# Reordering of the FFN phase's Vector and Tensor engine loops, with the statistics and quantisation-scale helpers split in two

A Trainium2 kernel in raw Bass, reviewed for correctness before it was run.

## The reference

~~~python
import numpy as np
import jax
import jax.numpy as jnp
def _softmax(x, axis=-1):
    return jax.nn.softmax(x, axis=axis)
def _gelu(x):
    return jax.nn.gelu(x, approximate=True)
def _silu(x):
    return jax.nn.silu(x)
def _sigmoid(x):
    return jax.nn.sigmoid(x)
def _layernorm(x, axis=-1, eps=1e-05):
    m = jnp.mean(x, axis=axis, keepdims=True)
    v = jnp.var(x, axis=axis, keepdims=True)
    return (x - m) / jnp.sqrt(v + eps)
def _scatter_add(tgt, idx, src, axis=0):
    return tgt.at[idx].add(src)
def _segment_sum(src, seg, n):
    return jax.ops.segment_sum(src, seg, n)
kernel_name = 'mk_perceiver_d1_seqx_r4_3a2d67'
def setup_inputs(seed: int=0):
    np.random.seed(seed)
    _w = jnp.asarray
    def _rec_inputs():
        import jax
        import jax.numpy as jnp
        _rk = jax.random.key(seed)
        x = -0.0002928 + 1 * jax.random.normal(jax.random.fold_in(_rk, 1), (64, 64, 256), jnp.float32)
        _lenS = 64 - jax.random.randint(jax.random.fold_in(_rk, 7), (64,), 0, max(1, 64 // 4) + 1, jnp.int32)
        _lenS2 = 256 - jax.random.randint(jax.random.fold_in(_rk, 8), (64,), 0, max(1, 256 // 4) + 1, jnp.int32)
        _ctx_1024P = jax.random.normal(jax.random.fold_in(_rk, 11), (64, 16, 256), jnp.float32)
        _ctx_1024c = jax.random.dirichlet(jax.random.fold_in(_rk, 511), 0.3 * jnp.ones((16,), jnp.float32), (64, 256))
        _ctx_1024t = jnp.einsum('bsk,bkd->bsd', _ctx_1024c, _ctx_1024P)
        _ctx_1024t = _ctx_1024t * jax.lax.rsqrt(jnp.mean(jnp.square(_ctx_1024t)) + 1e-12) * 0.953939
        ctx_1024 = -1.39393e-06 + 0.999914 * (_ctx_1024t + 0.3 * jax.random.normal(jax.random.fold_in(_rk, 611), (64, 256, 256), jnp.float32))
        return (x, ctx_1024)
    x, ctx_1024 = _rec_inputs()
    def _L0_xattn_setup():
        import jax, jax.numpy as jnp
        import numpy as np
        D_MODEL = 256
        N_HEADS = 16
        D_KEYS = D_MODEL // N_HEADS
        key = jax.random.key(seed)
        ks = jax.random.split(key, 11)
        B, L, S = (2, 512, 512)
        inp = {'queries': jax.random.normal(ks[0], (B, L, D_MODEL), dtype=jnp.float32), 'keys': jax.random.normal(ks[1], (B, S, D_MODEL), dtype=jnp.float32), 'values': jax.random.normal(ks[2], (B, S, D_MODEL), dtype=jnp.float32), 'Wq': jax.random.normal(ks[3], (D_MODEL, D_MODEL), dtype=jnp.float32) / np.sqrt(D_MODEL), 'bq': jax.random.normal(ks[4], (D_MODEL,), dtype=jnp.float32) / np.sqrt(D_MODEL), 'Wk': jax.random.normal(ks[5], (D_MODEL, D_MODEL), dtype=jnp.float32) / np.sqrt(D_MODEL), 'bk': jax.random.normal(ks[6], (D_MODEL,), dtype=jnp.float32) / np.sqrt(D_MODEL), 'Wv': jax.random.normal(ks[7], (D_MODEL, D_MODEL), dtype=jnp.float32) / np.sqrt(D_MODEL), 'bv': jax.random.normal(ks[8], (D_MODEL,), dtype=jnp.float32) / np.sqrt(D_MODEL), 'Wo': jax.random.normal(ks[9], (D_MODEL, D_MODEL), dtype=jnp.float32) / np.sqrt(D_MODEL), 'bo': jax.random.normal(ks[10], (D_MODEL,), dtype=jnp.float32) / np.sqrt(D_MODEL)}
        return inp
    _L0_xattn_all = _L0_xattn_setup()
    _L0_xattn_in = {k: v for k, v in _L0_xattn_all.items() if k in ('Wq', 'bq', 'Wk', 'bk', 'Wv', 'bv', 'Wo', 'bo')}
    del _L0_xattn_all
    def _L0_attn_setup():
        import jax, jax.numpy as jnp
        import numpy as np
        D_MODEL = 256
        N_HEADS = 16
        D_HEAD = D_MODEL // N_HEADS
        key = jax.random.key(seed)
        ks = jax.random.split(key, 5)
        s = 0.02
        return {'x': jax.random.normal(ks[0], (4, 512, D_MODEL), dtype=jnp.float32), 'w_qkv': jax.random.normal(ks[1], (D_MODEL, 3 * D_MODEL), dtype=jnp.float32) * s, 'b_qkv': jnp.zeros((3 * D_MODEL,), dtype=jnp.float32), 'w_out': jax.random.normal(ks[2], (D_MODEL, D_MODEL), dtype=jnp.float32) * s, 'b_out': jnp.zeros((D_MODEL,), dtype=jnp.float32)}
    _L0_attn_all = _L0_attn_setup()
    _L0_attn_in = {k: v for k, v in _L0_attn_all.items() if k in ('w_qkv', 'b_qkv', 'w_out', 'b_out')}
    del _L0_attn_all
    def _L0_ffn_setup():
        import jax, jax.numpy as jnp
        import numpy as np
        HIDDEN = 256
        INNER = 1024
        def _weight_quant(w):
            scale = 1.0 / jnp.clip(jnp.mean(jnp.abs(w)), 1e-05)
            wq = jnp.clip(jnp.round(w * scale), -1.0, 1.0) / scale
            return w + jax.lax.stop_gradient(wq - w)
        def _act_quant(x):
            scale = 127.0 / jnp.clip(jnp.max(jnp.abs(x), axis=-1, keepdims=True), 1e-05)
            xq = jnp.clip(jnp.round(x * scale), -128.0, 127.0) / scale
            return x + jax.lax.stop_gradient(xq - x)
        def _bitlinear(x, w):
            return jnp.einsum('bsi,oi->bso', _act_quant(x), _weight_quant(w))
        key = jax.random.key(seed)
        k0, k1, k2, k3 = jax.random.split(key, 4)
        x = jax.random.normal(k0, (4, 512, HIDDEN), dtype=jnp.float32)
        w_gate = jax.random.normal(k1, (INNER, HIDDEN), dtype=jnp.float32) / np.sqrt(HIDDEN)
        w_up = jax.random.normal(k2, (INNER, HIDDEN), dtype=jnp.float32) / np.sqrt(HIDDEN)
        w_down = jax.random.normal(k3, (HIDDEN, INNER), dtype=jnp.float32) / np.sqrt(INNER)
        return {'x': x, 'w_gate': w_gate, 'w_up': w_up, 'w_down': w_down}
    _L0_ffn_all = _L0_ffn_setup()
    _L0_ffn_in = {k: v for k, v in _L0_ffn_all.items() if k in ('w_gate', 'w_up', 'w_down')}
    del _L0_ffn_all
    return {'x': x, 'ctx_1024': ctx_1024, 'L0_xattn_Wq': _L0_xattn_in['Wq'], 'L0_xattn_bq': _L0_xattn_in['bq'], 'L0_xattn_Wk': _L0_xattn_in['Wk'], 'L0_xattn_bk': _L0_xattn_in['bk'], 'L0_xattn_Wv': _L0_xattn_in['Wv'], 'L0_xattn_bv': _L0_xattn_in['bv'], 'L0_xattn_Wo': _L0_xattn_in['Wo'], 'L0_xattn_bo': _L0_xattn_in['bo'], 'L0_attn_w_qkv': _L0_attn_in['w_qkv'], 'L0_attn_b_qkv': _L0_attn_in['b_qkv'], 'L0_attn_w_out': _L0_attn_in['w_out'], 'L0_attn_b_out': _L0_attn_in['b_out'], 'L0_ffn_w_gate': _L0_ffn_in['w_gate'], 'L0_ffn_w_up': _L0_ffn_in['w_up'], 'L0_ffn_w_down': _L0_ffn_in['w_down']}
def reference(x, ctx_1024, L0_xattn_Wq, L0_xattn_bq, L0_xattn_Wk, L0_xattn_bk, L0_xattn_Wv, L0_xattn_bv, L0_xattn_Wo, L0_xattn_bo, L0_attn_w_qkv, L0_attn_b_qkv, L0_attn_w_out, L0_attn_b_out, L0_ffn_w_gate, L0_ffn_w_up, L0_ffn_w_down):
    import jax
    import jax.numpy as jnp
    def _L0_xattn_ref(queries, keys, values, Wq, bq, Wk, bk, Wv, bv, Wo, bo):
        import jax, jax.numpy as jnp
        import numpy as np
        D_MODEL = 256
        N_HEADS = 16
        D_KEYS = D_MODEL // N_HEADS
        B, L, _ = queries.shape
        S = keys.shape[1]
        H, E = (N_HEADS, D_KEYS)
        scale = E ** (-0.5)
        q = (queries @ Wq.T + bq).reshape(B, L, H, E)
        k = (keys @ Wk.T + bk).reshape(B, S, H, E)
        v = (values @ Wv.T + bv).reshape(B, S, H, E)
        scores = jnp.einsum('blhe,bshe->bhls', q, k)
        attn = jax.nn.softmax(scores * scale, axis=-1)
        out = jnp.einsum('bhls,bshe->blhe', attn, v).reshape(B, L, H * E)
        return out @ Wo.T + bo
    def _L0_attn_ref(x, w_qkv, b_qkv, w_out, b_out):
        import jax, jax.numpy as jnp
        import numpy as np
        D_MODEL = 256
        N_HEADS = 16
        D_HEAD = D_MODEL // N_HEADS
        B, T, C = x.shape
        qkv = x @ w_qkv + b_qkv
        q, k, v = jnp.split(qkv, 3, axis=-1)
        def heads(t):
            return t.reshape(B, T, N_HEADS, D_HEAD).transpose(0, 2, 1, 3)
        q, k, v = (heads(q), heads(k), heads(v))
        att = jnp.einsum('bhqd,bhkd->bhqk', q, k) / jnp.sqrt(jnp.float32(D_HEAD))
        causal = jnp.tril(jnp.ones((T, T), dtype=bool))
        att = jnp.where(causal, att, -jnp.inf)
        att = jax.nn.softmax(att, axis=-1)
        y = jnp.einsum('bhqk,bhkd->bhqd', att, v)
        y = y.transpose(0, 2, 1, 3).reshape(B, T, C)
        return y @ w_out + b_out
    def _L0_ffn_ref(x, w_gate, w_up, w_down):
        import jax, jax.numpy as jnp
        import numpy as np
        HIDDEN = 256
        INNER = 1024
        def _weight_quant(w):
            scale = 1.0 / jnp.clip(jnp.mean(jnp.abs(w)), 1e-05)
            wq = jnp.clip(jnp.round(w * scale), -1.0, 1.0) / scale
            return w + jax.lax.stop_gradient(wq - w)
        def _act_quant(x):
            scale = 127.0 / jnp.clip(jnp.max(jnp.abs(x), axis=-1, keepdims=True), 1e-05)
            xq = jnp.clip(jnp.round(x * scale), -128.0, 127.0) / scale
            return x + jax.lax.stop_gradient(xq - x)
        def _bitlinear(x, w):
            return jnp.einsum('bsi,oi->bso', _act_quant(x), _weight_quant(w))
        gate = jax.nn.silu(_bitlinear(x, w_gate))
        up = _bitlinear(x, w_up)
        return _bitlinear(gate * up, w_down)
    x = x + _L0_xattn_ref(_layernorm(x, axis=-1), ctx_1024, ctx_1024, L0_xattn_Wq, L0_xattn_bq, L0_xattn_Wk, L0_xattn_bk, L0_xattn_Wv, L0_xattn_bv, L0_xattn_Wo, L0_xattn_bo)
    x = x + _L0_attn_ref(_layernorm(x, axis=-1), L0_attn_w_qkv, L0_attn_b_qkv, L0_attn_w_out, L0_attn_b_out)
    x = x + _L0_ffn_ref(_layernorm(x, axis=-1), L0_ffn_w_gate, L0_ffn_w_up, L0_ffn_w_down)
    return x
_drawn_inputs = setup_inputs
def setup_inputs(seed=0):
    import zlib
    import numpy as np
    out = dict(_drawn_inputs(seed))
    spreads = {'L0_attn_b_qkv': (0.0, 0.287), 'L0_attn_b_out': (0.0, 0.1)}
    factors = {'L0_xattn_bq': 4.361, 'L0_xattn_bk': 8.0}
    for name, (base, spread) in spreads.items():
        noise = np.random.default_rng([zlib.crc32(name.encode()), seed]).standard_normal(out[name].shape)
        drawn = base * np.exp(spread * noise) if base else spread * noise
        out[name] = jnp.asarray(drawn.astype(out[name].dtype))
    for name, factor in factors.items():
        out[name] = (out[name] * factor).astype(out[name].dtype)
    return out
~~~

## The kernel before

This version passed the check below.

Parts that the change does not touch are left out, as marked.

~~~python
import concourse.bass as bass
from concourse import mybir
from contextlib import ExitStack
F32 = mybir.dt.float32
BF16 = mybir.dt.bfloat16
F32R = mybir.dt.float32r
ALU = mybir.AluOpType
ACT = mybir.ActivationFunctionType
AX = mybir.AxisListType
P = 128
L = 64
S = 256
D = 256
H = 16
E = D // H
KT = D // P
PAIRS = H // 2
INNER = 1024
IT = INNER // P
EPS = 1e-5
ROUND = 12582912.0
def block_kernel(nc, x, ctx_t, wq, bq, wk, bk, wv, bv, wo, bo, w_qkv, b_qk, b_v2, w_out, b_out,
                 w_gate, w_up, w_down, ident, q_mask, q_mask8, h_mask, causal, out):
    B = x.shape[0]
    NT = B * L // P
# ... lines 26 to 29 left out
    with ctx:
        def sb(name, shape, dt=F32):
            return ctx.enter_context(nc.sbuf_tensor(name, shape, dt))
        def sem(name):
            return ctx.enter_context(nc.semaphore(name))
        psum = ctx.enter_context(nc.psum_tensor("psum", [P, 8, 512], F32))
# ... lines 36 to 183 left out
        def pe_xt(pe, t):
            pe.wait_ge(xn_done, t + 1)
            if not isinstance(t, int) or t > 1:
                pe.wait_ge(y_ev, t - 1)
            for k in range(KT):
# ... lines 189 to 204 left out
                for n, (w, c) in enumerate(((wkh, ch), (wkh, cl), (wkl, ch))):
                    for k in range(KT):
                        last = nc.tensor.matmul(k_ps[:, m, :], w[:, k, cols], c[s][:, k, :],
                                                start=n + k == 0, stop=n == 2 and k == KT - 1)
            last.then_inc(k_mm, 1)
        def pe_v(pe, t, s):
            b = t * 2 + s
            pe.wait_ge(ch_done, b + 1)
            pe.wait_ge(cl_done, b + 1)
            pe.wait_ge(v_ev, b)
            if not isinstance(t, int) or t > 0:
                pe.wait_ge(r_ev, b - 1)
            for kh in range(2):
                keys = slice(kh * P, (kh + 1) * P)
                for n, (c, w) in enumerate(((ch, wvh), (ch, wvl), (cl, wvh))):
                    for k in range(KT):
                        last = nc.tensor.matmul(v_ps[:, kh, :], c[s][:, k, keys], w[:, k, :],
                                                start=n + k == 0, stop=n == 2 and k == KT - 1)
            last.then_inc(v_mm, 1)
        def pe_scores(pe, t, s):
            b = t * 2 + s
            pe.wait_ge(k_ev, b * 4 + 4)
            pe.wait_ge(kl_ev, b * 4 + 4)
            pe.wait_ge(qbd_done, b * 3 + 3)
            for g in range(4):
                m = g // 2
                if not isinstance(b, int) or b > 0:
                    pe.wait_ge((pt_dve, pt_act)[g % 2], b * 2 + m - 1)
                for u in range(2):
                    heads = slice(2 * u, 2 * u + 2)
                    out_s = sp[g][:, u * S:(u + 1) * S]
                    nc.tensor.matmul(out_s, qbh[s][g % 2][:, m, heads, :].rearrange("p a q -> p (a q)"),
                                     kx[g % 2][:, m, :], start=True, stop=False)
                    last = nc.tensor.matmul(
                        out_s, qbl[s][rows(g), m, heads, :].rearrange("p a q -> p (a q)"),
                        kx[g % 2][rows(g), m, :], start=False, stop=True)
                last.then_inc(s_mm, 1)
        def pe_transpose(pe, t, s):
            b = t * 2 + s
            for g in range(4):
                pe.wait_ge(exp_done, b * 8 + 2 * g + 2)
                for u in range(2):
                    for kh in range(2):
                        c = (2 * u + kh) * P
                        last = nc.tensor.transpose(sp[g][:, c:c + P],
                                                   probs[:, 2 * g + u, kh * P:(kh + 1) * P], id_sb[:])
                last.then_inc(t_mm, 1)
        def pe_r(pe, t, s, last_one=False):
            b = t * 2 + s
            pe.wait_ge(rm_done, b + 1)
            if not last_one:
                pe.wait_ge(v_ev, b + 2)
            for m in range(KT):
                last = nc.tensor.transpose(r_ps[:, m, :], rm[:, m, :], id_sb[:])
            last.then_inc(r_mm, 1)
        def pe_pv(pe, t, s):
            b = t * 2 + s
            pe.wait_ge(v_ev, b + 1)
            pe.wait_ge(o_ev, b)
            for m in range(KT):
                pe.wait_ge(pt_dve, b * 2 + m + 1)
                pe.wait_ge(pt_act, b * 2 + m + 1)
                for kh in range(2):
                    for c in range(4):
                        j = 4 * m + c
                        last = nc.tensor.matmul(op[32 * c:32 * c + 32, m * P:(m + 1) * P],
                                                v_sb[s][:, kh, 32 * j:32 * j + 32],
                                                probsT[:, j, kh, :], start=kh == 0, stop=kh == 1)
            last.then_inc(pv_mm, 1)
        def pe_out(pe, t, last_tile):
            pe.wait_ge(o_ev, t * 2 + 2)
            pe.wait_ge(ql_ev, t * 2 + (2 if last_tile else 4))
            for k in range(KT):
                last = nc.tensor.matmul(y_ps, oT[:, k, :], wo_sb[:, k, :],
                                        start=k == 0, stop=k == KT - 1)
            last.then_inc(y_mm, 1)
        def dve_stats(v, t, src, arrived=None):
            if arrived is not None:
                v.wait_ge(arrived[0], arrived[1])
            v.wait_ge(stats_s[0], t * 3)
            v.wait_ge(xn_s[0], t)
            nc.vector.bn_stats(stat[:], src).then_inc(stats_s[0], 1)
            v.drain()
            nc.vector.bn_aggr(mv[:], stat[:]).then_inc(stats_s[0], 1)
            v.wait_ge(stats_s[0], t * 3 + 2)
            v.wait_ge(rstd_s[0], t)
            nc.vector.tensor_scalar(vare[:], mv[:, 1:2], EPS, None, ALU.add).then_inc(stats_s[0], 1)
        stats_s, xn_s, rstd_s = [stats], [xn_done], [rstd_done]
        def dve_xn(v, t, src, free, per_tile=1):
            v.wait_ge(rstd_s[0], t + 1)
            v.wait_ge(free, t * per_tile)
            nc.vector.tensor_scalar(xn[:], src, mv[:, 0:1], rstd[:, 0:1],
                                    ALU.subtract, ALU.mult).then_inc(xn_s[0], 1)
        def dve_v(v, t, s):
            v.wait_ge(v_mm, t * 2 + s + 1)
            nc.vector.tensor_tensor(v_sb[s][:], v_ps, bv_sb[:].unsqueeze(1).to_broadcast([P, 2, D]),
                                    ALU.add).then_inc(v_ev, 1)
        def dve_k(v, t, s):
            b = t * 2 + s
            for hb in range(2):
                v.wait_ge(k_ev, b * 4 + 2 * hb + 2)
                for m in range(KT):
                    nc.vector.scalar_tensor_tensor(
                        kx[hb][half(1 - hb), m, :], k_ps[half(hb), m, :], bk_sb[half(hb), m:m + 1],
                        kx[hb][half(hb), m, :].bitcast(F32), ALU.add,
                        ALU.subtract).then_inc(kl_ev, 1)
        def dve_q(v, t):
            v.wait_ge(qbd_done, t * 6)
            v.wait_ge(q_ev, t * 2 + 2)
            for m in range(KT):
                nc.vector.scalar_tensor_tensor(ql[:, m, :], q_ps[:, m, :], bq_sb[:, m:m + 1],
                                               qh[:, m, :].bitcast(F32), ALU.add,
                                               ALU.subtract).then_inc(ql_ev, 1)
            for hb in range(2):
                for to in range(2):
                    nc.vector.tensor_copy(qd[hb][half(to)], qh[half(hb)].bitcast(F32))\
                      .then_inc(qd_done, 1)
        def dve_pt(v, t, s, groups=(0, 2)):
            b = t * 2 + s
            for g in groups:
                v.wait_ge(t_mm, b * 4 + g + 1)
                nc.vector.tensor_copy(probsT[:, 2 * g:2 * g + 2, :, :].rearrange("p a b c -> p (a b c)"),
                                      sp[g]).then_inc(pt_dve, 1)
        def dve_inverse(v, t, s):
            b = t * 2 + s
            v.wait_ge(exp_done, b * 8 + 8)
            v.wait_ge(rm_done, b)
            nc.vector.reciprocal(rinv[:], rsum[:]).then_inc(inv_done, 1)
        def dve_o(v, t, s):
            b = t * 2 + s
            v.wait_ge(pv_mm, b + 1)
            v.wait_ge(r_ev, b + 1)
            v.wait_ge(o_ev, b)
            nc.vector.tensor_tensor(o_prod[:], o_ps, r_sb[:], ALU.mult).then_inc(op_done, 1)
            v.wait_ge(op_done, b + 1)
            nc.vector.tensor_tensor(oT[:, :, s * L:(s + 1) * L], o_prod[:, :, 0, :],
                                    o_prod[:, :, 1, :], ALU.add).then_inc(o_ev, 1)
        def dve_y(v, t):
            v.wait_ge(y_mm, t + 1)
            v.wait_ge(xb_done, t + 1)
            r = x_all[:, bass.ds(t, 1), :].rearrange("p a d -> p (a d)")
            nc.vector.tensor_tensor(r, y_ps, r, ALU.add).then_inc(y_ev, 1)
        def dve_max(v, t, s):
            b = t * 2 + s
            for g in range(4):
                v.wait_ge(s_mm, b * 4 + g + 1)
                nc.vector.tensor_reduce(nmax[:, 2 * g:2 * g + 2],
                                        sp[g].rearrange("p (u s) -> p u s", u=2), AX.X, ALU.max,
                                        negate=True).then_inc(max_done, 1)
        def act_xt(a, t):
            a.wait_ge(xt_mm, t + 1)
            nc.scalar.activation(xnT[:], xt_ps, ACT.Copy).then_inc(xt_ev, 1)
        def act_q(a, t):
            a.wait_ge(q_mm, t + 1)
            a.wait_ge(qd_done, t * 4)
            a.wait_ge(ql_ev, t * 2)
            for m in range(KT):
                nc.scalar.activation(qh[:, m, :], q_ps[:, m, :], ACT.Identity,
                                     bias=bq_sb[:, m:m + 1]).then_inc(q_ev, 1)
        def act_c(a, t, s):
            a.wait_ge(c_in[s], (t + 1) * 16)
            if not isinstance(t, int) or t > 0:
                a.wait_ge(v_mm, t * 2 + s - 1)
                a.wait_ge(k_mm, t * 2 + s - 1)
# ... lines 369 to 381 left out
        def act_r(a, t, s):
# ... lines 383 to 385 left out
            nc.scalar.activation(r_sb[:].rearrange("p m h q -> p m (h q)"), r_ps,
                                 ACT.Copy).then_inc(r_ev, 1)
        def act_exp(a, t, s, before=None, q_of=None):
            b = t * 2 + s
            a.wait_ge(inv_done, b)
            for g in range(4):
                if g == 2 and q_of is not None:
                    act_q(a, q_of)
                if g == (2 if s == 0 else 3) and before is not None:
                    act_r(a, *before)
                a.wait_ge(max_done, b * 4 + g + 1)
# ... lines 397 to 409 left out
        def pool_qbd(p, t, s):
            if not isinstance(t, int) or t > 0:
                p.wait_ge(s_mm, t * 8 + 4 * s - 4)
            for q, qb, ready, count in ((qd[0], qbh[s][0], qd_done, 2), (qd[1], qbh[s][1], qd_done, 4),
# ... lines 414 to 432 left out
        with nc.Block() as block:
            @block.sync
            def _(sp_):
                sp_.dma_start(x_sb[:], x_v[0]).then_inc(x_in, 16)
                sp_.dma_start(c_sb[0][:], c_v[0, 0]).then_inc(c_in[0], 16)
                for dst, src in SET1:
                    sp_.dma_start(dst, src).then_inc(w1_in, 16)
                sp_.dma_start(c_sb[1][:], c_v[0, 1]).then_inc(c_in[1], 16)
                for dst, src in SET2:
                    sp_.dma_start(dst, src).then_inc(w2_in, 16)
                for dst, src in SET3:
                    sp_.dma_start(dst, src).then_inc(w3_in, 16)
                with sp_.Fori(0, NT - 1) as t:
                    sp_.wait_ge(xn_done, t + 1)
# ... lines 447 to 490 left out
            def _(v):
                nc.vector.memset(minus_half[:], -0.5).then_inc(const_set, 1)
                nc.vector.memset(ones[:], 1.0).then_inc(const_set, 1)
                nc.vector.memset(v2[:], 0.0).then_inc(const_set, 1)
                dve_stats(v, 0, x_sb[:], (x_in, 16))
                dve_xn(v, 0, x_sb[:], xt_mm)
                v.wait_ge(w1_in, 16 * len(SET1))
# ... lines 498 to 506 left out
                def body(t, first, last):
                    if not first:
                        dve_o(v, t - 1, 1)
                    if not last:
                        dve_stats(v, t + 1, x_sb[:], (x_in, (t + 2) * 16))
                    dve_inverse(v, t, 0)
                    if not last:
# ... lines 514 to 538 left out
            def _(a):
# ... lines 540 to 546 left out
                def body(t, last):
# ... lines 548 to 551 left out
                    if not last:
                        act_c(a, t + 1, 0)
                    act_exp(a, t, 1, (t, 0), None if last else t + 1)
                    if not last:
                        act_k(a, t + 1, 0)
# ... lines 557 to 633 left out
        y2_ps = bank[7][:, 0:D]
        at = lambda t: x_all[:, bass.ds(t, 1), :].rearrange("p a d -> p (a d)")
        wb = [wg_b[:].rearrange("p k n -> p (k n)"), wu_b[:].rearrange("p k n -> p (k n)"),
              wd_b[:].rearrange("p k n -> p (k n)")]
# ... lines 638 to 658 left out
        def dve_wternary(v, i):
# ... lines 660 to 663 left out
            for n in range(2):
                half = slice(n * INNER, (n + 1) * INNER)
                nc.vector.tensor_scalar(wb[i][:, half], w_raw[i][:, half], -ROUND, None,
                                        ALU.add).then_inc(wq_step, 1)
        def pe_xt2(pe, t):
# ... lines 669 to 744 left out
        def dve_y2(v, t):
            v.wait_ge(y2_mm, t + 1)
            v.wait_ge(xb2_done, t + 1)
            nc.vector.tensor_tensor(at(t), y2_ps, at(t), ALU.add).then_inc(y2_ev, 1)
        def dve_v2(v, t, par):
            v.wait_ge(v2_mm, t + 1)
            if not isinstance(t, int) or t > 1:
                v.wait_ge(v2_ev, t * 4 - 4)
            nc.vector.tensor_tensor(v2b[par][:], v2_ps, bv2_sb[:], ALU.add).then_inc(v2b_done, 1)
# ... lines 754 to 756 left out
        def act_qk(a, t, par):
            a.wait_ge(qk_mm, t + 1)
            if not isinstance(t, int) or t > 1:
                a.wait_ge(s2_mm, t - 1)
            for m in range(2 * KT):
# ... lines 762 to 791 left out
        def pool_xb2(p, t):
            p.wait_ge(xn2_done, t + 1)
            nc.gpsimd.tensor_tensor(at(t), at(t), bout_sb[:], ALU.add).then_inc(xb2_done, 1)
        with nc.Block() as block:
            @block.tensor
# ... lines 797 to 831 left out
            def _(v):
# ... lines 833 to 836 left out
                for t in range(3):
                    dve_stats(v, t, at(t))
                    dve_xn(v, t, at(t), xt2_mm)
                    if t > 0:
                        dve_v2(v, t - 1, t - 1)
                dve_max2(v, 0)
                dve_sub2(v, 0)
                def body(t, par, first=False, ahead3=True, ahead2=True, ahead1=True,
                         scale=False, ternary=None):
                    if ahead3:
                        dve_stats(v, t + 3, at(t + 3))
                    dve_sum2(v, t)
                    if ahead3:
                        dve_xn(v, t + 3, at(t + 3), xt2_mm)
                    if ahead2:
                        dve_v2(v, t + 2, par)
                    if scale:
                        dve_wscale(v)
                    if ternary is not None:
                        dve_wternary(v, ternary)
                    if ahead1:
# ... lines 858 to 874 left out
            def _(a):
# ... lines 876 to 881 left out
                act_exp2(a, 0)
                def body(t, par, ahead3=True, ahead2=True, ahead1=True, sums=(), rounded=None):
                    if ahead2:
                        act_qk(a, t + 2, par)
                    for i in sums:
                        act_wabs(a, i)
                    if rounded is not None:
                        act_wround(a, rounded)
                    act_pt2(a, t)
                    if ahead3:
                        act_xt2(a, t + 3)
                    if ahead1:
                        act_exp2(a, t + 1)
                        act_v2(a, t + 1, 1 - par)
                body(0, 0, sums=(0, 1))
                body(1, 1, sums=(2,))
                with a.Fori(1, NT // 2 - 2) as n:
                    body(n * 2, 0)
                    body(n * 2 + 1, 1)
                body(NT - 4, 0, rounded=0)
                body(NT - 3, 1, ahead3=False, rounded=1)
                body(NT - 2, 0, ahead3=False, ahead2=False, rounded=2)
                body(NT - 1, 1, ahead3=False, ahead2=False, ahead1=False)
            @block.gpsimd
            def _(p):
                p.wait_ge(w2_in, 16 * len(SET2))
                pool_rstd(p, 0)
                pool_xb2(p, 0)
                pool_rstd(p, 1)
                pool_kbd8(p, 0, 0)
                pool_xb2(p, 1)
                pool_rstd(p, 2)
                pool_kbd8(p, 1, 1)
                pool_xb2(p, 2)
                def body(t, par, ahead3=True, ahead2=True):
                    if ahead3:
                        pool_rstd(p, t + 3)
                    pool_norm2(p, t)
                    if ahead2:
                        pool_kbd8(p, t + 2, par)
                    if ahead3:
                        pool_xb2(p, t + 3)
                body(0, 0)
                body(1, 1)
                with p.Fori(1, NT // 2 - 2) as n:
                    body(n * 2, 0)
                    body(n * 2 + 1, 1)
                body(NT - 4, 0)
                body(NT - 3, 1, ahead3=False)
                body(NT - 2, 0, ahead3=False, ahead2=False)
                body(NT - 1, 1, ahead3=False, ahead2=False)
        stats3 = sem("stats3")
        rstd3_done = sem("rstd3_done")
        xn3_done = sem("xn3_done")
        aq = sem("aq")
        fgu_done = sem("fgu_done")
        xs_done = sem("xs_done")
        xq_done = sem("xq_done")
        xqt_mm = sem("xqt_mm")
        xqt_ev = sem("xqt_ev")
        gate_mm = sem("gate_mm")
        up_mm = sem("up_mm")
        silu_done = sem("silu_done")
        hid_done = sem("hid_done")
        up_ev = sem("up_ev")
        hqs = sem("hqs")
        fd_done = sem("fd_done")
        hs_done = sem("hs_done")
        hq_done = sem("hq_done")
        ht_mm = sem("ht_mm")
        ht_ev = sem("ht_ev")
        down_mm = sem("down_mm")
        fin_done = sem("fin_done")
        out_done = [sem(f"out_done{s}") for s in range(2)]
        stats_s, xn_s, rstd_s = [stats3], [xn3_done], [rstd3_done]
        xqt_ps = bank[0][:, 0:D].rearrange("p (k t) -> p k t", k=KT)
        g_ps, u_ps, h_ps = bank[1:3], bank[3:5], bank[5:7]
        d_ps = bank[7][:, 0:D]
        def dve_scale_x(v, t):
            v.wait_ge(xn3_done, t + 1)
            nc.vector.tensor_reduce(amax[:], xn[:], AX.X, ALU.max,
                                    apply_absolute_value=True).then_inc(aq, 1)
            v.wait_ge(aq, t * 3 + 1)
            nc.vector.tensor_scalar(amaxc[:], amax[:], EPS, 1.0 / 127.0, ALU.max,
                                    ALU.mult).then_inc(aq, 1)
            v.wait_ge(aq, t * 3 + 2)
            v.wait_ge(xs_done, t)
            nc.vector.reciprocal(ascale[:], amaxc[:]).then_inc(aq, 1)
        def dve_fgu(v, t, par):
            v.wait_ge(aq, t * 3 + 2)
            if not isinstance(t, int) or t > 1:
                v.wait_ge(up_ev, t * 2 - 2)
            nc.vector.tensor_scalar(fgu[par][:], w_mean[:, 0:2], amaxc[:, 0:1], None,
                                    ALU.mult).then_inc(fgu_done, 1)
        def dve_clip_x(v, t):
            v.wait_ge(xs_done, t + 1)
            nc.vector.tensor_scalar(xq[:], xq[:], ROUND + 127.0, ROUND - 128.0, ALU.min,
                                    ALU.max).then_inc(xq_done, 1)
        def dve_hmax(v, t, par):
            v.wait_ge(hid_done, t * 2 + 2)
            nc.vector.tensor_reduce(hmax[:], hid[par], AX.X, ALU.max,
                                    apply_absolute_value=True).then_inc(hqs, 1)
        def dve_scale_h(v, t):
            v.wait_ge(hqs, t * 3 + 1)
            nc.vector.tensor_scalar(hmaxc[:], hmax[:], EPS, 1.0 / 127.0, ALU.max,
                                    ALU.mult).then_inc(hqs, 1)
            v.wait_ge(hqs, t * 3 + 2)
            v.wait_ge(hs_done, t)
            nc.vector.reciprocal(hscale[:], hmaxc[:]).then_inc(hqs, 1)
        def dve_fd(v, t, par):
            v.wait_ge(hqs, t * 3 + 2)
            if not isinstance(t, int) or t > 1:
                v.wait_ge(fin_done, t - 1)
            nc.vector.tensor_scalar(fd[par][:], hmaxc[:], w_mean[:, 2:3], None,
                                    ALU.mult).then_inc(fd_done, 1)
        def dve_clip_h(v, t):
            v.wait_ge(hs_done, t + 1)
            nc.vector.tensor_scalar(hq[:], hq[:], ROUND + 127.0, ROUND - 128.0, ALU.min,
                                    ALU.max).then_inc(hq_done, 1)
        def dve_fin(v, t, par):
            v.wait_ge(down_mm, t + 1)
            v.wait_ge(fd_done, t + 1)
            v.wait_ge(out_done[par], t * 8 - 8 * par)
            nc.vector.scalar_tensor_tensor(y_sb[par][:], d_ps, fd[par][:, 0:1], at(t), ALU.mult,
                                           ALU.add).then_inc(fin_done, 1)
        def act_scale_x(a, t):
            a.wait_ge(aq, t * 3 + 3)
            a.wait_ge(xqt_mm, t)
            nc.scalar.activation(xq[:], xn[:], ACT.Copy, bias=ROUND,
                                 scale=ascale[:, 0:1]).then_inc(xs_done, 1)
        def act_xqt(a, t):
            a.wait_ge(xqt_mm, t + 1)
            a.wait_ge(up_mm, t * 2)
            nc.scalar.activation(xqT[:], xqt_ps, ACT.Copy, bias=-ROUND).then_inc(xqt_ev, 1)
        def act_silu_up(a, t, par):
            a.wait_ge(fgu_done, t + 1)
            if not isinstance(t, int) or t > 1:
                a.wait_ge(hs_done, t - 1)
            for n in range(2):
                half = slice(n * 512, (n + 1) * 512)
                a.wait_ge(gate_mm, t * 2 + n + 1)
                a.wait_ge(hid_done, t * 2)
                nc.scalar.activation(silu[:, half], g_ps[n], ACT.Silu,
                                     scale=fgu[par][:, 0:1]).then_inc(silu_done, 1)
                a.wait_ge(up_mm, t * 2 + n + 1)
                nc.scalar.activation(hid[par][:, half], u_ps[n], ACT.Copy,
                                     scale=fgu[par][:, 1:2]).then_inc(up_ev, 1)
        def pool_hid(p, t, par):
            for n in range(2):
                half = slice(n * 512, (n + 1) * 512)
                p.wait_ge(up_ev, t * 2 + n + 1)
                nc.gpsimd.tensor_tensor(hid[par][:, half], hid[par][:, half], silu[:, half],
                                        ALU.mult).then_inc(hid_done, 1)
        def act_scale_h(a, t, par):
            a.wait_ge(hqs, t * 3 + 3)
            a.wait_ge(ht_mm, t * 2)
            nc.scalar.activation(hq[:], hid[par], ACT.Copy, bias=ROUND,
                                 scale=hscale[:, 0:1]).then_inc(hs_done, 1)
        def act_ht(a, t):
            for n in range(2):
                a.wait_ge(ht_mm, t * 2 + n + 1)
                a.wait_ge(down_mm, t)
                nc.scalar.activation(hqT[:, 4 * n:4 * n + 4, :].rearrange("p a b -> p (a b)"),
                                     h_ps[n], ACT.Copy, bias=-ROUND).then_inc(ht_ev, 1)
        def pe_xq(pe, t):
            pe.wait_ge(xq_done, t + 1)
            pe.wait_ge(xqt_ev, t)
            for k in range(KT):
                last = nc.tensor.transpose(xqt_ps[:, k, :], xq[:, k * P:(k + 1) * P], id_sb[:])
            last.then_inc(xqt_mm, 1)
        def pe_gate_up(pe, t):
            pe.wait_ge(xqt_ev, t + 1)
            for n in range(2):
                for w, ps, sem_, free in ((wg_b, g_ps, gate_mm, silu_done),
                                          (wu_b, u_ps, up_mm, up_ev)):
                    if not isinstance(t, int) or t > 0:
                        pe.wait_ge(free, t * 2 + n - 1)
                    for k in range(KT):
                        last = nc.tensor.matmul(ps[n], xqT[:, k, :],
                                                w[:, k, n * 512:(n + 1) * 512],
                                                start=k == 0, stop=k == KT - 1)
                    last.then_inc(sem_, 1)
        def pe_ht(pe, t):
            pe.wait_ge(hq_done, t + 1)
            pe.wait_ge(ht_ev, t * 2)
            for n in range(2):
                for c in range(4):
                    f = (4 * n + c) * P
                    last = nc.tensor.transpose(h_ps[n][:, c * P:(c + 1) * P], hq[:, f:f + P],
                                               id_sb[:])
                last.then_inc(ht_mm, 1)
        def pe_down(pe, t):
            pe.wait_ge(fin_done, t)
            for k in range(IT):
                if k % 4 == 0:
                    pe.wait_ge(ht_ev, t * 2 + k // 4 + 1)
                last = nc.tensor.matmul(d_ps, hqT[:, k, :], wd_b[:, k, :],
                                        start=k == 0, stop=k == IT - 1)
            last.then_inc(down_mm, 1)
        with nc.Block() as block:
            @block.sync
            def _(sp_):
                with sp_.Fori(0, NT // 2) as n:
                    for par in range(2):
                        sp_.wait_ge(fin_done, n * 2 + par + 1)
                        sp_.dma_start(out_v[bass.ds(n * 2 + par, 1)].rearrange("a p d -> (a p) d"),
                                      y_sb[par][:]).then_inc(out_done[par], 16)
                for par in range(2):
                    sp_.wait_ge(out_done[par], 16 * (NT // 2))
            @block.tensor
            def _(pe):
                pe_xq(pe, 0)
                pe.wait_ge(wq_step, 9)
                pe_gate_up(pe, 0)
                pe_xq(pe, 1)
                def body(t, ahead2=True, ahead1=True):
                    if ahead1:
                        pe_gate_up(pe, t + 1)
                    if ahead2:
                        pe_xq(pe, t + 2)
                    if not isinstance(t, int) or t > 0:
                        pe_ht(pe, t - 1)
                    if not isinstance(t, int) or t > 1:
                        pe_down(pe, t - 2)
                body(0)
                body(1)
                with pe.Fori(2, NT - 2) as t:
                    body(t)
                body(NT - 2, ahead2=False)
                body(NT - 1, ahead2=False, ahead1=False)
                pe_ht(pe, NT - 1)
                pe_down(pe, NT - 2)
                pe_down(pe, NT - 1)
            @block.vector
            def _(v):
                v.wait_ge(y2_ev, NT)
                for t in range(3):
                    dve_stats(v, t, at(t))
                    dve_xn(v, t, at(t), xs_done)
                    dve_scale_x(v, t)
                    if t < 2:
                        dve_fgu(v, t, t)
                    dve_clip_x(v, t)
                def body(t, par, ahead3=True, ahead2=True):
                    dve_hmax(v, t, par)
                    if ahead3:
                        dve_stats(v, t + 3, at(t + 3))
                    dve_scale_h(v, t)
                    if ahead2:
                        dve_fgu(v, t + 2, par)
                    if ahead3:
                        dve_xn(v, t + 3, at(t + 3), xs_done)
                        dve_scale_x(v, t + 3)
                    if not isinstance(t, int) or t > 1:
                        dve_fin(v, t - 2, par)
                    dve_fd(v, t, par)
                    dve_clip_h(v, t)
                    if ahead3:
                        dve_clip_x(v, t + 3)
                body(0, 0)
                body(1, 1)
                with v.Fori(1, NT // 2 - 2) as n:
                    body(n * 2, 0)
                    body(n * 2 + 1, 1)
                body(NT - 4, 0)
                body(NT - 3, 1, ahead3=False)
                body(NT - 2, 0, ahead3=False, ahead2=False)
                body(NT - 1, 1, ahead3=False, ahead2=False)
                dve_fin(v, NT - 2, 0)
                dve_fin(v, NT - 1, 1)
            @block.scalar
            def _(a):
                act_scale_x(a, 0)
                act_xqt(a, 0)
                act_scale_x(a, 1)
                act_silu_up(a, 0, 0)
                act_xqt(a, 1)
                act_scale_x(a, 2)
                def body(t, par, ahead3=True, ahead2=True, ahead1=True):
                    if ahead1:
                        act_silu_up(a, t + 1, 1 - par)
                    if ahead2:
                        act_xqt(a, t + 2)
                    act_scale_h(a, t, par)
                    if ahead3:
                        act_scale_x(a, t + 3)
                    if not isinstance(t, int) or t > 0:
                        act_ht(a, t - 1)
                body(0, 0)
                body(1, 1)
                with a.Fori(1, NT // 2 - 2) as n:
                    body(n * 2, 0)
                    body(n * 2 + 1, 1)
                body(NT - 4, 0)
                body(NT - 3, 1, ahead3=False)
                body(NT - 2, 0, ahead3=False, ahead2=False)
                body(NT - 1, 1, ahead3=False, ahead2=False, ahead1=False)
                act_ht(a, NT - 1)
            @block.gpsimd
            def _(p):
                for t in range(3):
                    pool_rstd(p, t)
                pool_hid(p, 0, 0)
                def body(t, par, ahead3=True, ahead1=True):
                    if ahead3:
                        pool_rstd(p, t + 3)
                    if ahead1:
                        pool_hid(p, t + 1, 1 - par)
                body(0, 0)
                body(1, 1)
                with p.Fori(1, NT // 2 - 2) as n:
                    body(n * 2, 0)
                    body(n * 2 + 1, 1)
                body(NT - 4, 0)
                body(NT - 3, 1, ahead3=False)
                body(NT - 2, 0, ahead3=False)
_NAMES = ["x", "ctx_t", "wq", "bq", "wk", "bk", "wv", "bv", "wo", "bo", "w_qkv", "b_qk", "b_v2", "w_out",
          "b_out", "w_gate", "w_up", "w_down", "ident", "q_mask", "q_mask8", "h_mask", "causal"]
def kernel(**inputs):
    import numpy as np
    import concourse.bacc as bacc
    from concourse.bass_utils import run_bass_kernel_spmd
    a = {n: np.asarray(v) for n, v in inputs.items()}
    p = np.arange(P)
    q_mask = (((p // E) % 4)[:, None] == np.arange(4)) * np.float32(E ** -0.5)
    q_mask8 = ((p // E)[:, None] == np.arange(8)) * np.float32(E ** -0.5)
    h_mask = (p // L)[:, None] == (np.arange(2 * E) // E)[None, :]
    big = np.float32(3e38)
    causal = np.where(np.arange(L)[None, :] <= (p % L)[:, None], np.float32(0), -big)
    per_partition = lambda b: b.reshape(-1, P).T
    laid = [a["x"], a["ctx_1024"].transpose(0, 2, 1), a["L0_xattn_Wq"].T, per_partition(a["L0_xattn_bq"]),
            a["L0_xattn_Wk"].T, per_partition(a["L0_xattn_bk"]), a["L0_xattn_Wv"].T, a["L0_xattn_bv"],
            a["L0_xattn_Wo"].T, a["L0_xattn_bo"], a["L0_attn_w_qkv"], per_partition(a["L0_attn_b_qkv"][:2 * D]),
            a["L0_attn_b_qkv"][2 * D:],
            a["L0_attn_w_out"], a["L0_attn_b_out"], a["L0_ffn_w_gate"].T, a["L0_ffn_w_up"].T,
            a["L0_ffn_w_down"].T, np.eye(P, dtype=np.float32), q_mask.astype(np.float32),
            q_mask8.astype(np.float32), h_mask.astype(np.float32),
            causal.astype(np.float32)]
    nc = bacc.Bacc("TRN2", target_bir_lowering=False, num_devices=1)
    arrays, args = {}, []
    for name, v in zip(_NAMES, laid):
        v = np.ascontiguousarray(v)
        arrays[f"in_{name}"] = v
        args.append(nc.dram_tensor(f"in_{name}", v.shape, mybir.dt.from_np(v.dtype),
                                   kind="ExternalInput").ap())
    out = nc.dram_tensor("out", a["x"].shape, F32, kind="ExternalOutput").ap()
# ... lines 1228 to 1231 left out
~~~

## The change

The change shortens the stalls between dependent Vector instructions in the quantised FFN phase. It splits the mean/variance, activation-scale and hidden-scale helpers so that independent work sits between each producer and its consumer. The down-projection dequantisation factor for tile t-1 is now computed in the next trip, with one more call after the last trip. The Tensor engine issues the down projection of tile t-2 ahead of the hidden transposes of tile t-1.

~~~diff
--- before.py
+++ after.py
@@ -278,15 +278,19 @@
                 last = nc.tensor.matmul(y_ps, oT[:, k, :], wo_sb[:, k, :],
                                         start=k == 0, stop=k == KT - 1)
             last.then_inc(y_mm, 1)
         def dve_stats(v, t, src, arrived=None):
+            dve_mean(v, t, src, arrived)
+            dve_vare(v, t)
+        def dve_mean(v, t, src, arrived=None):
             if arrived is not None:
                 v.wait_ge(arrived[0], arrived[1])
             v.wait_ge(stats_s[0], t * 3)
             v.wait_ge(xn_s[0], t)
             nc.vector.bn_stats(stat[:], src).then_inc(stats_s[0], 1)
             v.drain()
             nc.vector.bn_aggr(mv[:], stat[:]).then_inc(stats_s[0], 1)
+        def dve_vare(v, t):
             v.wait_ge(stats_s[0], t * 3 + 2)
             v.wait_ge(rstd_s[0], t)
             nc.vector.tensor_scalar(vare[:], mv[:, 1:2], EPS, None, ALU.add).then_inc(stats_s[0], 1)
         stats_s, xn_s, rstd_s = [stats], [xn_done], [rstd_done]
@@ -956,12 +960,13 @@
         stats_s, xn_s, rstd_s = [stats3], [xn3_done], [rstd3_done]
         xqt_ps = bank[0][:, 0:D].rearrange("p (k t) -> p k t", k=KT)
         g_ps, u_ps, h_ps = bank[1:3], bank[3:5], bank[5:7]
         d_ps = bank[7][:, 0:D]
-        def dve_scale_x(v, t):
+        def dve_absmax_x(v, t):
             v.wait_ge(xn3_done, t + 1)
             nc.vector.tensor_reduce(amax[:], xn[:], AX.X, ALU.max,
                                     apply_absolute_value=True).then_inc(aq, 1)
+        def dve_scale_x(v, t):
             v.wait_ge(aq, t * 3 + 1)
             nc.vector.tensor_scalar(amaxc[:], amax[:], EPS, 1.0 / 127.0, ALU.max,
                                     ALU.mult).then_inc(aq, 1)
             v.wait_ge(aq, t * 3 + 2)
@@ -980,12 +985,13 @@
         def dve_hmax(v, t, par):
             v.wait_ge(hid_done, t * 2 + 2)
             nc.vector.tensor_reduce(hmax[:], hid[par], AX.X, ALU.max,
                                     apply_absolute_value=True).then_inc(hqs, 1)
-        def dve_scale_h(v, t):
+        def dve_unit_h(v, t):
             v.wait_ge(hqs, t * 3 + 1)
             nc.vector.tensor_scalar(hmaxc[:], hmax[:], EPS, 1.0 / 127.0, ALU.max,
                                     ALU.mult).then_inc(hqs, 1)
+        def dve_scale_h(v, t):
             v.wait_ge(hqs, t * 3 + 2)
             v.wait_ge(hs_done, t)
             nc.vector.reciprocal(hscale[:], hmaxc[:]).then_inc(hqs, 1)
         def dve_fd(v, t, par):
@@ -1098,12 +1104,12 @@
                     if ahead1:
                         pe_gate_up(pe, t + 1)
                     if ahead2:
                         pe_xq(pe, t + 2)
+                    if not isinstance(t, int) or t > 1:
+                        pe_down(pe, t - 2)
                     if not isinstance(t, int) or t > 0:
                         pe_ht(pe, t - 1)
-                    if not isinstance(t, int) or t > 1:
-                        pe_down(pe, t - 2)
                 body(0)
                 body(1)
                 with pe.Fori(2, NT - 2) as t:
                     body(t)
@@ -1117,25 +1123,32 @@
                 v.wait_ge(y2_ev, NT)
                 for t in range(3):
                     dve_stats(v, t, at(t))
                     dve_xn(v, t, at(t), xs_done)
+                    dve_absmax_x(v, t)
                     dve_scale_x(v, t)
                     if t < 2:
                         dve_fgu(v, t, t)
                     dve_clip_x(v, t)
                 def body(t, par, ahead3=True, ahead2=True):
                     dve_hmax(v, t, par)
                     if ahead3:
-                        dve_stats(v, t + 3, at(t + 3))
+                        dve_mean(v, t + 3, at(t + 3))
+                    if not isinstance(t, int) or t > 0:
+                        dve_fd(v, t - 1, 1 - par)
+                    dve_unit_h(v, t)
+                    if ahead3:
+                        dve_vare(v, t + 3)
                     dve_scale_h(v, t)
                     if ahead2:
                         dve_fgu(v, t + 2, par)
                     if ahead3:
                         dve_xn(v, t + 3, at(t + 3), xs_done)
-                        dve_scale_x(v, t + 3)
+                        dve_absmax_x(v, t + 3)
                     if not isinstance(t, int) or t > 1:
                         dve_fin(v, t - 2, par)
-                    dve_fd(v, t, par)
+                    if ahead3:
+                        dve_scale_x(v, t + 3)
                     dve_clip_h(v, t)
                     if ahead3:
                         dve_clip_x(v, t + 3)
                 body(0, 0)
@@ -1146,8 +1159,9 @@
                 body(NT - 4, 0)
                 body(NT - 3, 1, ahead3=False)
                 body(NT - 2, 0, ahead3=False, ahead2=False)
                 body(NT - 1, 1, ahead3=False, ahead2=False)
+                dve_fd(v, NT - 1, 1)
                 dve_fin(v, NT - 2, 0)
                 dve_fin(v, NT - 1, 1)
             @block.scalar
             def _(a):
~~~

## The check

The check is the build for the chip, then a run in the instruction-level simulator with its race detector on. The run must end, and the outputs must be finite and agree with the reference within bounds. The ways it can end:

A. it passes
B. a data race: two accesses to the same memory (SBUF, PSUM or DRAM) that nothing orders, a PSUM bank conflict among them
C. a semaphore race: a wait that different increments can meet, or an increment or clear that is not ordered with a wait and can change what the wait sees
D. deadlock or hang: instructions wait on each other for ever, whether the build finds the cycle, the simulator stops, or the run times out
E. NaN or inf turns up in an output or on the way
F. wrong values: finite, but they differ from the reference by more than the check allows
G. a read of memory that was never written or still holds another tile's data, or an access out of bounds
H. the build refuses the kernel: no space, an operand or instruction that the hardware rules do not allow, or a check of the builder such as low-precision accumulation
I. the chip stops the program with an error

## The review, before the run

**Deadlock.** In trip t the Tensor engine needs only results from trip t-1 of the other engines.
- `pe_gate_up(t+1)` needs `act_xqt(t+1)`, and `pe_xq(t+2)` needs `dve_clip_x(t+2)`.
- `pe_down(t-2)` needs `dve_fin(t-3)` and `act_ht(t-2)`. `pe_ht(t-1)` needs `dve_clip_h(t-1)` and `act_ht(t-2)`.
- `dve_fin(t-2)` now precedes `dve_scale_x(t+3)`. It waits on `pe_down(t-2)`, which does not need that scale.
- `act_scale_h(t)` needs `ht_mm >= 2t`, from `pe_ht(t-1)`. `act_ht(t-1)` needs `down_mm >= t-1`, now issued earlier.

No cycle appears. The tail also closes: `pe_ht(NT-1)`, `pe_down(NT-2)` and `pe_down(NT-1)` find their counts.

**Counts for `fd`.**
- Trip 0 issues none, trips 1 to NT-1 issue tiles 0 to NT-2, and `dve_fd(v, NT - 1, 1)` closes the series, giving NT increments.
- `dve_fin(t-2)` wants `fd_done >= t-1`, and t increments have been issued by then.
- `dve_fd(t-1)` waits `fin_done >= t-2`. `fin(t-3)` ran in the previous trip. At n=1 the value is 0, which is harmless.
- Parity holds: tile t-1 uses `fd[1 - par]`, and `fin(t-2)` reads `fd[par]`.

**Other counters.** `stats3`, `aq` and `hqs` still advance by three per tile, all from the Vector queue in order. `dve_fgu(t+2)` reads `amaxc` before `dve_scale_x(t+3)` overwrites it. Between the two, `dve_absmax_x(t+3)` increments `aq`, and the overwrite waits for that increment. This reuse is safe.

**PSUM and `hqT`.** `pe_down` writes bank 7 after `fin_done`. `pe_ht` writes banks 5 and 6 after `ht_ev`. `act_ht` rewrites `hqT` only after `down_mm`. Swapping the two Tensor calls is safe.

**`mv`, `stat`, `vare`.** The split leaves every wait in place, including the `v.drain()` between `bn_stats` and `bn_aggr`.

**`hmaxc`, the doubtful buffer.** It has one copy. `dve_unit_h(t)` writes it, and the reciprocal and `dve_fd` read it.

Before the change, `dve_fd(t)` ran in trip t, and `dve_hmax(t+1)` followed it. The next write of `hmaxc` waited `hqs >= 3(t+1)+1`, which is that `hmax`'s increment. On the in-order queue this also proved that the earlier `fd` read had finished.

Now the order is `dve_hmax(t)`, `dve_mean(t+3)`, `dve_fd(t-1)`, `dve_unit_h(t)`. The write `nc.vector.tensor_scalar(hmaxc[:], hmax[:], ...)` waits only for `hqs >= 3t+1`. That increment comes from `dve_hmax(t)`, issued before the `fd` read. For t=1, `fd(0)` waits `hqs >= 2` and reads `hmaxc`. `unit_h(1)` waits `hqs >= 4`, already met by `hmax(1)`, and writes `hmaxc`. Nothing waits for `fd_done >= 1`, and no drain stands between them. In the last trips, without `dve_mean`, the pattern is the same.

The open question is whether the detector objects to a read followed by a write on one engine. The kernel suggests that it does:
- `dve_fd` waits on the Vector engine's own `fin_done` only because `dve_fin` reads `fd[par]`.
- `act_silu_up` waits on ScalarE's own `hs_done` only because `act_scale_h` reads `hid[par]`.
- `dve_o` waits on its own `o_ev` before rewriting `o_prod`.

The visible same-engine reuses in this phase were all covered before, directly or through a later completion. Physically the values are likely right, since both instructions are tiny and in order, so wrong numbers are unlikely.

**Numerics, layout, build.** Operands, dtypes and shapes are unchanged, and no new tile is allocated. Each scale is still written before use. Loop expressions such as `(t - 1) * 3 + 2` resemble existing ones.

**Least trusted place:** `dve_fd(v, t - 1, 1 - par)` directly before `dve_unit_h(v, t)`, over `hmaxc`.

Chances: A 37%, B 55%, C 2%, D 2%, E 0.5%, F 1.5%, G 0.5%, H 1%, I 0.5%.

Forecast: B

## The result

The version failed with a data race.

~~~text
RaceCondition: Single-core race (core 0)
WRITE(hmaxc) without proper synchronization with prior op READ(hmaxc) which is DVE instruction #1663, but this WRITE is only synchronized with DVE instructions through #1661.
Prior Instruction I-3123 : DVE TensorScalarPtr wait:S[hqs]>=2 out=[dt.float32@fd0_set:[[1, 128], [1, 1]]] in=[dt.float32@hmaxc_set:[[1, 128], [1, 1]], dt.float32@w_mean_set+2:[[3, 128], [1, 1]]] op0=AluOpType.mult reverse0=False op1=AluOpType.bypass reverse1=False apply_transpose=False is_tensor_scalar_addr=False is_scalar_tensor_tensor=False is_tensor_tensor_scan=False negate_second_output=False  update:S[fd_done]++1
Current Instruction I-3125 : DVE TensorScalarPtr wait:S[hqs]>=4 out=[dt.float32@hmaxc_set:[[1, 128], [1, 1]]] in=[dt.float32@hmax_set:[[1, 128], [1, 1]], 0.00001, 0.007874015748031496] op0=AluOpType.max reverse0=False op1=AluOpType.mult reverse1=False apply_transpose=False is_tensor_scalar_addr=False is_scalar_tensor_tensor=False is_tensor_tensor_scan=False negate_second_output=False  update:S[hqs]++1
~~~

## The repair

A later version passed the same check. Against the failing version:

~~~diff
--- before.py
+++ after.py
@@ -982,18 +982,19 @@
             v.wait_ge(xs_done, t + 1)
             nc.vector.tensor_scalar(xq[:], xq[:], ROUND + 127.0, ROUND - 128.0, ALU.min,
                                     ALU.max).then_inc(xq_done, 1)
         def dve_hmax(v, t, par):
             v.wait_ge(hid_done, t * 2 + 2)
             nc.vector.tensor_reduce(hmax[:], hid[par], AX.X, ALU.max,
                                     apply_absolute_value=True).then_inc(hqs, 1)
         def dve_unit_h(v, t):
             v.wait_ge(hqs, t * 3 + 1)
+            v.wait_ge(fd_done, t)
             nc.vector.tensor_scalar(hmaxc[:], hmax[:], EPS, 1.0 / 127.0, ALU.max,
                                     ALU.mult).then_inc(hqs, 1)
         def dve_scale_h(v, t):
             v.wait_ge(hqs, t * 3 + 2)
             v.wait_ge(hs_done, t)
             nc.vector.reciprocal(hscale[:], hmaxc[:]).then_inc(hqs, 1)
         def dve_fd(v, t, par):
             v.wait_ge(hqs, t * 3 + 2)
             if not isinstance(t, int) or t > 1:
@@ -1129,24 +1130,24 @@
                     if t < 2:
                         dve_fgu(v, t, t)
                     dve_clip_x(v, t)
                 def body(t, par, ahead3=True, ahead2=True):
                     dve_hmax(v, t, par)
                     if ahead3:
                         dve_mean(v, t + 3, at(t + 3))
                     if not isinstance(t, int) or t > 0:
                         dve_fd(v, t - 1, 1 - par)
-                    dve_unit_h(v, t)
                     if ahead3:
                         dve_vare(v, t + 3)
-                    dve_scale_h(v, t)
+                    dve_unit_h(v, t)
                     if ahead2:
                         dve_fgu(v, t + 2, par)
+                    dve_scale_h(v, t)
                     if ahead3:
                         dve_xn(v, t + 3, at(t + 3), xs_done)
                         dve_absmax_x(v, t + 3)
                     if not isinstance(t, int) or t > 1:
                         dve_fin(v, t - 2, par)
                     if ahead3:
                         dve_scale_x(v, t + 3)
                     dve_clip_h(v, t)
                     if ahead3:
~~~

## Which parts matter

Each of these was run through the same check:

- only the part of the repair at lines 991 to 991 (from `nc.vector.tensor_scalar(hmaxc[:], hmax[:], EPS, 1.0 / 127.0, ALU.max,`) of the failing version: passed the check
- only the part of the repair at lines 1138 to 1144 (from `dve_unit_h(v, t)`) of the failing version: failed with a data race, as before

## Why

**Cause.** `hmaxc` has a single copy. In this version two neighbouring Vector calls use it in each trip from the second on:

- `dve_fd(v, t - 1, 1 - par)` reads it.
- `dve_unit_h(v, t)` then overwrites it.

The write waits only on `v.wait_ge(hqs, t * 3 + 1)`.

**The trip in the message.** The prior instruction writes `fd0` and waits `S[hqs]>=2`. That is `(t - 1) * 3 + 2` with t = 1, so it is `dve_fd` for tile 0, issued in trip 1. The current instruction waits `S[hqs]>=4`, which is `1 * 3 + 1`, so it is `dve_unit_h` for tile 1 in the same trip.

The fourth increment of `hqs` comes from `dve_hmax` of tile 1. The Vector order in that trip is:

1. `dve_hmax`
2. `bn_stats`
3. the drain
4. `bn_aggr`
5. `dve_fd`
6. `dve_unit_h`

The awaited increment is therefore older than the read, and reaching it says nothing about that read. The drain is also older. The increment that marks the end of the read is `fd_done`, and nothing between the two instructions waits for it.

**The number #1661.** The read is #1663, and the write is ordered only through #1661. Counting back past `bn_aggr`, #1661 is the drain if drains are numbered, or `bn_stats` if they are not. Either fits the drain as the last ordering point. The message does not say which.

**Why the earlier version passed.** There `dve_fd(v, t, par)` ran late in trip t, and `dve_hmax` of the next trip followed it. The next write of `hmaxc` waited for that later `hmax`. On the in-order queue its completion covered the read as well. Moving `dve_fd` behind `dve_hmax` put the read after the increment that had covered it. The wait's text and count did not change.

**The repair.** The added `v.wait_ge(fd_done, t)` in `dve_unit_h` removes the fault. In trip t, `dve_fd` has been issued for tiles 0 to t-1, so the count reaches t exactly when the read of tile t-1 completes. In trip 0 the wait is for zero and holds at once. It cannot block for ever, because all t increments come from earlier Vector instructions. The run with this part alone passed the check.

This is a real completion order between read and write, so it cures the missing order and does not hide it from the checker.

The reordering of `dve_vare`, `dve_unit_h`, `dve_fgu` and `dve_scale_h` does not cure the fault. Alone, it failed with a data race as before. In the trips with `ahead3` it puts `dve_vare` between the read and the write, but its waits on `stats3` and `rstd3_done` do not cover `dve_fd`. An instruction in between is not an order.

The Tensor engine swap and the split of the activation-scale helper stay in the version that passed, and neither touches `hmaxc`, so they are not at fault.

**Not settled.** The message names one pair. By the code, the same pair is unordered in every later trip, but no run lists them. Moving `dve_fd` back in front of `dve_hmax` should also restore the order (not run).

## On a chip

Harm on a chip is not shown. The VectorE page of the Trainium skill measures stale results for a same-engine read after a write, whereas this is a write after a read on an in-order engine, where the later instruction must first read `hmax` and pass through the pipeline. By inference it would probably give the right values, so the report may be the checker's objection alone, but no shown page measures this direction.

## The review in hindsight

The review was right on the letter, the buffer and the pair of instructions. The deciding step was asking which instruction produces the awaited count: "That increment comes from `dve_hmax(t)`, issued before the `fd` read." With t=1 it worked out the waits for `hqs` of 2 and 4 that the tool later printed, and it noted that nothing waits for `fd_done >= 1`.

What it left open was whether a read followed by a write on one engine counts. It answered from the kernel's own habits, such as `dve_o` waiting on its own `o_ev` before rewriting `o_prod`. Those waits were good evidence, and the run confirmed the reading.

One detail is incomplete. For trip 1 the review named only `hmax`'s increment as the ordering point, although `v.drain()` inside `dve_mean` comes later and fits the tool's #1661 better. The conclusion is the same, since the drain too precedes the read.

## What to carry to other kernels

When a call moves within one engine's stream, recheck every single-copy buffer it reads. Find the next write of that buffer, and ask whether the increment its wait counts still comes from the read itself or from a compute instruction after it in that engine's in-order queue, directly or through another engine that had waited for such an increment, or whether a drain stands between the read and the write. A wait can keep its text and count and still stop covering a reader that has moved behind the producer of that increment. The checker used here wanted a completion order even between a read and a later write on the same engine, and in the run with only the reordering, placing another compute instruction (`dve_vare`) between them was no substitute.
